# A change to a kernel

A Trainium2 kernel in raw Bass. Each change is traced through the code before it is run; then its result is given, and at the end why.

## The inputs

The reference program's inputs, by name, type and shape:

~~~text
x: float32 [4, 256, 256]
cond_1024: float32 [4, 128]
L0_cond_W3: float32 [128, 256]
L0_cond_b3: float32 [256]
L0_cond_W2: float32 [256, 256]
L0_cond_b2: float32 [256]
L0_ffn_ln_w: float32 [256]
L0_ffn_ff_ln_w: float32 [256]
L0_ffn_wq: float32 [256, 2048]
L0_ffn_wk: float32 [256, 512]
L0_ffn_wv: float32 [256, 512]
L0_ffn_wo: float32 [2048, 256]
L0_ffn_wg: float32 [256, 16]
L0_ffn_w1: float32 [16, 256, 256]
L0_ffn_w3: float32 [16, 256, 256]
L0_ffn_w2: float32 [16, 256, 256]
~~~

## The kernel

This version passes the check below.

~~~python
from contextlib import ExitStack
import numpy as np
import concourse.bass as bass
from concourse import mybir
from concourse.alu_op_type import AluOpType as ALU
F32 = mybir.dt.float32
F32R = mybir.dt.float32r
BF16 = mybir.dt.bfloat16
ACT = mybir.ActivationFunctionType
X = mybir.AxisListType.X
P = 128
B, S, D = 4, 256, 256
NT = B * S // P
KD = D // P
HEADS, KV, HD = 32, 8, 64
GH = HEADS // KV
E, TOPK = 16, 4
EPS = 1e-5
QKV = GH * HD + 2 * HD
ROT = (GH + 1) * HD
WQ, WO = KD * QKV, 2 * D
EW = 3 * KD * D
BIG = 3.0e38
SMALL = dict(cond=0, b3=4, ln=6, ffln=8, wg=10, ident=42)
NSMALL = 170
def build(nc, small, w3, w2c, b2, xT, xn, rope, mask, attw, expw, out):
    with ExitStack() as outer:
        def sem(name):
            return outer.enter_context(nc.semaphore(name))
        def keep(name, shape, dt=F32):
            return outer.enter_context(nc.sbuf_tensor(name, shape, dt))
        sm = keep("sm", [P, NSMALL])
        ident = sm[:, SMALL["ident"]:SMALL["ident"] + P]
        ident_bf = keep("ident_bf", [P, P], BF16)
        mask_sb = keep("mask_sb", [P, P], BF16)
        ones = keep("ones", [P, P])
        y = keep("y", [P, NT, D])
        actT_hi = keep("actT_hi", [P, KD, B * S], F32R)
        actT_lo = keep("actT_lo", [P, KD, B * S], F32R)
        ss = keep("ss", [P, 2, NT])
        var = keep("var", [P, 2, NT])
        rstd = keep("rstd", [P, 2, NT])
        nt1 = keep("nt1", [P, 2, NT])
        hn = keep("hn", [P, 2, 2, D])
        junk = keep("junk", [P, 2, D])
        exp_raw = keep("exp_raw", [P, 2, EW])
        wg_hi = keep("wg_hi", [P, KD, E], F32R)
        wg_lo = keep("wg_lo", [P, KD, E], F32R)
        gates = keep("gates", [P, NT, E])
        psum = outer.enter_context(nc.psum_tensor("psum", [P, 8, 512], F32))
        with ExitStack() as att:
            def tmp(name, shape, dt=F32):
                return att.enter_context(nc.sbuf_tensor(name, shape, dt))
            hT_hi = tmp("hT_hi", [P, KD, B * S], F32R)
            hT_lo = tmp("hT_lo", [P, KD, B * S], F32R)
            att_raw = tmp("att_raw", [P, WQ + WO])
            att_hi = tmp("att_hi", [P, 2, WQ + WO], F32R)
            att_lo = tmp("att_lo", [P, 2, WQ + WO], F32R)
            rope_sb = tmp("rope_sb", [P, 2, 2, ROT])
            xTs = tmp("xTs", [P, KD, B * S])
            xa = tmp("xa", [P, KD, B * S])
            w3_sb = tmp("w3_sb", [P, D])
            w2_raw = tmp("w2_raw", [P, KD, D])
            w2_hi = tmp("w2_hi", [P, KD, D], F32R)
            w2_lo = tmp("w2_lo", [P, KD, D], F32R)
            b2_sb = tmp("b2_sb", [1, 2, D])
            vsum = tmp("vsum", [P, B, KD])
            qemb = tmp("qemb", [P, KD, B])
            rc = tmp("rc", [P, 2, ROT])
            rs_ = tmp("rs_", [P, 2, ROT])
            rot = tmp("rot", [P, 2, ROT + HD])
            qT_hi = tmp("qT_hi", [P, 2, S], F32R)
            qT_lo = tmp("qT_lo", [P, 2, S], F32R)
            kT_hi = tmp("kT_hi", [P, S], F32R)
            kT_lo = tmp("kT_lo", [P, S], F32R)
            v_hi = tmp("v_hi", [P, B, 2, 3 * HD], F32R)
            v_lo = tmp("v_lo", [P, B, 2, 3 * HD], F32R)
            prob = tmp("prob", [P, 2, 2, 3 * P])
            pT_hi = tmp("pT_hi", [P, 2, 2, 3 * P], F32R)
            pT_lo = tmp("pT_lo", [P, 2, 2, 3 * P], F32R)
            nmax = tmp("nmax", [P, 2, 2, 2])
            rsum = tmp("rsum", [P, 2, 2, 2])
            rinv = tmp("rinv", [P, 2, 2, 2])
            oT_hi = tmp("oT_hi", [P, 2, 2, S], F32R)
            oT_lo = tmp("oT_lo", [P, 2, 2, S], F32R)
        with ExitStack() as moe:
            def etmp(name, shape, dt=F32):
                return moe.enter_context(nc.sbuf_tensor(name, shape, dt))
            exp_hi = etmp("exp_hi", [P, 2, EW], F32R)
            exp_lo = etmp("exp_lo", [P, 2, EW], F32R)
            sil = etmp("sil", [P, 2, 512])
            prod = etmp("prod", [P, 2, 512])
            aT_hi = etmp("aT_hi", [P, 2, 2, 512], F32R)
            aT_lo = etmp("aT_lo", [P, 2, 2, 512], F32R)
            x_sb = etmp("x_sb", [P, NT, D])
            logit = etmp("logit", [P, NT, E + 4])
            top = etmp("top", [P, NT, 8])
            left = etmp("left", [P, NT, E + 4])
            chosen = etmp("chosen", [P, NT, E])
            expl = etmp("expl", [P, NT, E])
            gsum = etmp("gsum", [P, NT])
        small_in = sem("small_in")
        cond_in = sem("cond_in")
        w2_in = sem("w2_in")
        x_in = [sem(f"x_in{b}") for b in range(B)]
        rope_in = sem("rope_in")
        mask_in = sem("mask_in")
        attw_in = sem("attw_in")
        expw_in = [sem("expw_in0"), sem("expw_in1")]
        xn_in = sem("xn_in")
        stored = sem("stored")
        consts_set = sem("consts_set")
        zeros_set = sem("zeros_set")
        qemb_ps = sem("qemb_ps")
        pre_dve = sem("pre_dve")
        w2h_set = sem("w2h_set")
        w2_split = sem("w2_split")
        pre_pool = sem("pre_pool")
        xq_scaled = sem("xq_scaled")
        xqh_set = sem("xqh_set")
        xql_set = sem("xql_set")
        cond_ps = sem("cond_ps")
        y_set = sem("y_set")
        sq_set = sem("sq_set")
        var_set = sem("var_set")
        std_set = sem("std_set")
        hn_set = sem("hn_set")
        hnT_ps = sem("hnT_ps")
        hh_set = sem("hh_set")
        hl_set = sem("hl_set")
        attw_split = sem("attw_split")
        attwo_split = sem("attwo_split")
        atth_set = sem("atth_set")
        proj_ps = sem("proj_ps")
        rope_mul = sem("rope_mul")
        vh_set = sem("vh_set")
        vl_set = sem("vl_set")
        rope_add = sem("rope_add")
        qkT_ps = sem("qkT_ps")
        qkh_set = sem("qkh_set")
        qkl_set = sem("qkl_set")
        score_ps = sem("score_ps")
        max_set = sem("max_set")
        exp_set = sem("exp_set")
        inv_set = sem("inv_set")
        norm_set = sem("norm_set")
        pT_ps = sem("pT_ps")
        pTh_set = sem("pTh_set")
        pTl_set = sem("pTl_set")
        pv_ps = sem("pv_ps")
        oh_set = sem("oh_set")
        ol_set = sem("ol_set")
        wo_ps = sem("wo_ps")
        x1_set = sem("x1_set")
        logit_ps = sem("logit_ps")
        logit_set = sem("logit_set")
        lshift = sem("lshift")
        lexp = sem("lexp")
        expw_split = sem("expw_split")
        exph_set = sem("exph_set")
        up1_ps = sem("up1_ps")
        up3_ps = sem("up3_ps")
        sil_set = sem("sil_set")
        prod_set = sem("prod_set")
        ah_set = sem("ah_set")
        al_set = sem("al_set")
        down_ps = sem("down_ps")
        acc_set = sem("acc_set")
        block = outer.enter_context(nc.Block())
        PJ, QO, PV = 4, 6, 7
        S_BANK, PT_BANK = 0, 2
        LAST = 4 * KV - 1
        def before(g, b):
            return (g, b - 1) if b else (g - 1, B - 1)
        def after(g, b):
            return (g, b + 1) if b < B - 1 else (g + 1, 0)
        def run_steps(eng, step):
            for b in range(B):
                step(0, b, b >= 1, b >= 2, True)
            with eng.Fori(1, KV - 1) as g:
                for b in range(B):
                    step(g, b, True, True, True)
            for b in range(B):
                step(KV - 1, b, True, True, b < B - 1)
        def wait(eng, s, count):
            if not isinstance(count, int) or count > 0:
                eng.wait_ge(s, count)
        @block.sync
        def _(sp):
            sp.dma_start(sm[:, :], small).then_inc(small_in, 16)
            sp.dma_start(w3_sb[:, :], w3).then_inc(cond_in, 16)
            xv = xT.rearrange("(k p) (b s) -> b p k s", p=P, b=B)
            for b in range(B):
                sp.dma_start(xTs[:, :, b * S:(b + 1) * S], xv[b]).then_inc(x_in[b], 16)
                if b == 0:
                    sp.dma_start(w2_raw[:, :, :], w2c.rearrange("(k p) n -> p k n", p=P)).then_inc(w2_in, 16)
                    sp.dma_start(b2_sb[:, 0, :], b2).then_inc(cond_in, 16)
                    sp.dma_start(b2_sb[:, 1, :], b2).then_inc(cond_in, 16)
            sp.dma_start(att_raw[:, :], attw[0]).then_inc(attw_in, 16)
            sp.dma_start(rope_sb[:, :, :, :], rope).then_inc(rope_in, 16)
            sp.dma_start(mask_sb[:, :], mask).then_inc(mask_in, 16)
            for e in range(2):
                sp.dma_start(exp_raw[:, e, :], expw[e]).then_inc(expw_in[e], 16)
            with sp.Fori(1, KV) as g:
                sp.wait_ge(attwo_split, g)
                sp.dma_start(att_raw[:, :], attw[g]).then_inc(attw_in, 16)
            sp.wait_ge(wo_ps, 4 * KV)
            sp.wait_ge(x1_set, 4 * KV)
            sp.dma_start(x_sb[:, :, :], xn.rearrange("(t p) d -> p t d", p=P)).then_inc(xn_in, 16)
            with sp.Fori(1, E // 2) as ep:
                for par in range(2):
                    sp.wait_ge(expw_split, 2 * ep + par - 1)
                    sp.dma_start(exp_raw[:, par, :], expw[2 * ep + par]).then_inc(expw_in[par], 16)
            ov = out.rearrange("(t p) d -> p t d", p=P)
            for c in range(4):
                sp.wait_ge(acc_set, 4 * (E - 1) + c + 1)
                sp.dma_start(ov[:, 2 * c:2 * c + 2, :], y[:, 2 * c:2 * c + 2, :]).then_inc(stored, 16)
            sp.wait_ge(stored, 64)
        @block.tensor
        def _(pe):
            def three(out_ap, sh, sl, mh, ml, start, stop):
                pe.matmul(out_ap, sh, mh, start=start, stop=False)
                pe.matmul(out_ap, sh, ml, start=False, stop=False)
                return pe.matmul(out_ap, sl, mh, start=False, stop=stop)
            pe.wait_ge(small_in, 16)
            pe.wait_ge(cond_in, 48)
            for k in range(KD):
                mm = pe.matmul(psum[:, 4, k * B:(k + 1) * B], w3_sb[:, k * P:(k + 1) * P],
                               sm[:, 0:B], start=True, stop=True)
            mm.then_inc(qemb_ps, 1)
            pe.wait_ge(w2_split, 1)
            pe.wait_ge(consts_set, 1)
            pe.wait_ge(zeros_set, 1)
            for b in range(B):
                pe.matmul(psum[:, b, :], ones[0:1, :], b2_sb[:, :, :].rearrange("p a d -> p (a d)"),
                          start=True, stop=False)
                pe.wait_ge(xql_set, b + 1)
                for t in range(2):
                    tok = slice(b * S + t * P, b * S + (t + 1) * P)
                    for k in range(KD):
                        mm = three(psum[:, b, t * D:(t + 1) * D], actT_hi[:, k, tok], actT_lo[:, k, tok],
                                   w2_hi[:, k, :], w2_lo[:, k, :], False, t == 1 and k == KD - 1)
                mm.then_inc(cond_ps, 1)
            def norm_T(n):
                b = n % B
                pe.wait_ge(hn_set, n + 1)
                for k in range(KD):
                    for t in range(2):
                        mm = pe.transpose(psum[:, 4 + b, k * S + t * P:k * S + (t + 1) * P],
                                          hn[:, n % 2, t, k * P:(k + 1) * P], ident)
                mm.then_inc(hnT_ps, 1)
            for n in range(B):
                norm_T(n)
            def proj(g, b, t):
                i = 4 * g + b
                if t == 0:
                    pe.wait_ge(attw_split, g + 1)
                    wait(pe, qkl_set, i)
                else:
                    wait(pe, vl_set, 2 * i)
                if isinstance(g, int) and g == 0:
                    pe.wait_ge(hl_set, B if b == 0 else b + 1)
                tok = slice(b * S + t * P, b * S + (t + 1) * P)
                for k in range(KD):
                    w = slice(k * QKV, (k + 1) * QKV)
                    mm = three(psum[:, PJ + t, 0:QKV], hT_hi[:, k, tok], hT_lo[:, k, tok],
                               att_hi[:, g % 2, w], att_lo[:, g % 2, w], k == 0, k == KD - 1)
                mm.then_inc(proj_ps, 1)
            def qkT(g, b):
                i = 4 * g + b
                pe.wait_ge(rope_add, i + 1)
                pe.wait_ge(vl_set, 2 * i + 2)
                wait(pe, x1_set, i - 3)
                for p in range(2):
                    for t in range(2):
                        pe.transpose(psum[:, QO, p * S + t * P:p * S + (t + 1) * P],
                                     rot[:, t, p * P:(p + 1) * P], ident)
                for t in range(2):
                    mm = pe.transpose(psum[:, PJ, t * P:(t + 1) * P], rot[:, t, 2 * P:3 * P], ident)
                mm.then_inc(qkT_ps, 1)
            def scores(g, b, p):
                i = 4 * g + b
                m = 2 * i + p
                pe.wait_ge(qkl_set, i + 1)
                wait(pe, exp_set, m)
                if isinstance(g, int) and g == 0 and b == 0 and p == 0:
                    pe.wait_ge(mask_in, 16)
                for t in range(2):
                    keys, cols = slice(0, (t + 1) * P), slice(t * P, t * P + (t + 1) * P)
                    q = slice(t * P, (t + 1) * P)
                    for n, (qs, ks) in enumerate(((qT_hi, kT_hi), (qT_hi, kT_lo), (qT_lo, kT_hi))):
                        for h in range(2):
                            r = slice(h * HD, (h + 1) * HD)
                            pe.matmul(psum[:, S_BANK + h, cols], qs[r, p, q], ks[r, keys],
                                      start=n == 0, stop=False)
                    for h in range(2):
                        mm = pe.matmul(psum[:, S_BANK + h, 2 * t * P:(2 * t + 1) * P], ident_bf[:, :],
                                       mask_sb[:, :], start=False, stop=True)
                mm.then_inc(score_ps, 1)
            def probT(g, b, p):
                m = 2 * (4 * g + b) + p
                pe.wait_ge(norm_set, m + 1)
                wait(pe, pTl_set, m)
                for h in range(2):
                    for blk in range(3):
                        mm = pe.transpose(psum[:, PT_BANK + h, blk * P:(blk + 1) * P],
                                          prob[:, p, h, blk * P:(blk + 1) * P], ident)
                mm.then_inc(pT_ps, 1)
            def value(g, b, p):
                m = 2 * (4 * g + b) + p
                pe.wait_ge(pTl_set, m + 1)
                wait(pe, ol_set, m)
                for h in range(2):
                    v = slice((1 - h) * HD, (1 - h) * HD + P)
                    for kt in range(2):
                        q = slice(kt * P, S)
                        pt = slice(2 * kt * P, 2 * kt * P + S - kt * P)
                        mm = three(psum[:, PV, q], v_hi[:, b, kt, v], v_lo[:, b, kt, v],
                                   pT_hi[:, p, h, pt], pT_lo[:, p, h, pt],
                                   h == 0 and kt == 0, h == 1 and kt == 1)
                mm.then_inc(pv_ps, 1)
            def output(g, b, later):
                i = 4 * g + b
                pe.wait_ge(ol_set, 2 * i + 2)
                pe.wait_ge(attwo_split, g + 1)
                wait(pe, x1_set, i)
                pe.wait_ge(qkl_set, later)
                for t in range(2):
                    q = slice(t * P, (t + 1) * P)
                    for p in range(2):
                        w = slice(WQ + p * D, WQ + (p + 1) * D)
                        mm = three(psum[:, QO, t * D:(t + 1) * D], oT_hi[:, b % 2, p, q], oT_lo[:, b % 2, p, q],
                                   att_hi[:, g % 2, w], att_lo[:, g % 2, w], p == 0, p == 1)
                mm.then_inc(wo_ps, 1)
            proj(0, 0, 0)
            proj(0, 0, 1)
            qkT(0, 0)
            def step(g, b, has1, has2, more):
                nxt, prv = after(g, b), before(g, b)
                scores(g, b, 0)
                if more:
                    proj(*nxt, 0)
                    proj(*nxt, 1)
                if has1:
                    probT(*prv, 1)
                    value(*prv, 0)
                scores(g, b, 1)
                if more:
                    qkT(*nxt)
                if has1:
                    value(*prv, 1)
                probT(g, b, 0)
                if has2:
                    output(*before(*prv), 4 * g + b + 1 + more)
            run_steps(pe, step)
            last = (KV - 1, B - 1)
            probT(*last, 1)
            value(*last, 0)
            value(*last, 1)
            output(*before(*last), 4 * KV)
            output(*last, 4 * KV)
            for n in range(B, 2 * B):
                norm_T(n)
            pe.wait_ge(hl_set, 2 * B)
            pe.wait_ge(pre_pool, 3)
            for tile in range(NT):
                tok = slice(tile * P, (tile + 1) * P)
                for k in range(KD):
                    three(psum[:, 0, tile * E:(tile + 1) * E], actT_hi[:, k, tok], actT_lo[:, k, tok],
                          wg_hi[:, k, :], wg_lo[:, k, :], k == 0, False)
                    mm = pe.matmul(psum[:, 0, tile * E:(tile + 1) * E], actT_lo[:, k, tok], wg_lo[:, k, :],
                                   start=False, stop=k == KD - 1)
            mm.then_inc(logit_ps, 1)
            pe.wait_ge(logit_set, 1)
            def up(e, par, hf, q):
                u = 4 * e + 2 * hf + q
                if hf == 0 and q == 0:
                    pe.wait_ge(expw_split, e + 1)
                wait(pe, prod_set, u - 1)
                tok = slice(hf * 512, (hf + 1) * 512)
                for w, s in ((0, up1_ps), (1, up3_ps)):
                    for k in range(KD):
                        c = slice((w * KD + k) * D + q * P, (w * KD + k) * D + (q + 1) * P)
                        mm = three(psum[:, 2 * q + w, :], exp_hi[:, par, c], exp_lo[:, par, c],
                                   actT_hi[:, k, tok], actT_lo[:, k, tok], k == 0, k == KD - 1)
                    mm.then_inc(s, 1)
            def down(e, par, hf):
                j = 2 * e + hf
                pe.wait_ge(al_set, 2 * j + 2)
                for c in range(2):
                    wait(pe, acc_set, 2 * j - 3 + c)
                    for tt in range(2):
                        tok = slice((2 * c + tt) * P, (2 * c + tt + 1) * P)
                        for q in range(2):
                            w = slice((2 * KD + q) * D, (2 * KD + q + 1) * D)
                            mm = three(psum[:, 4 + 2 * hf + c, tt * D:(tt + 1) * D],
                                       aT_hi[:, hf, q, tok], aT_lo[:, hf, q, tok],
                                       exp_hi[:, par, w], exp_lo[:, par, w], q == 0, q == 1)
                    mm.then_inc(down_ps, 1)
            def halves(ep, first):
                for par in range(2):
                    e = 2 * ep + par
                    for hf in range(2):
                        up(e, par, hf, 0)
                        up(e, par, hf, 1)
                        if hf:
                            down(e, par, 0)
                        elif par:
                            down(e - 1, 0, 1)
                        elif not first:
                            down(e - 1, 1, 1)
            halves(0, True)
            with pe.Fori(1, E // 2) as ep:
                halves(ep, False)
            down(E - 1, 1, 1)
        @block.scalar
        def _(act):
            act.wait_ge(w2_in, 16)
            act.activation(w2_hi[:, :, :], w2_raw[:, :, :], ACT.Copy).then_inc(w2h_set, 1)
            act.wait_ge(small_in, 16)
            act.activation(ident_bf[:, :], ident, ACT.Copy).then_inc(consts_set, 1)
            for b in range(B):
                tok = slice(b * S, (b + 1) * S)
                act.wait_ge(xq_scaled, b + 1)
                for k in range(KD):
                    ins = act.activation(actT_hi[:, k, tok], xa[:, k, tok], ACT.Copy, scale=qemb[:, k, b:b + 1])
                ins.then_inc(xqh_set, 1)
            def squares(n):
                b = n % B
                for t in range(2):
                    ins = act.activation(junk[:, t, :], y[:, 2 * b + t, :], ACT.Square,
                                         accum_out=ss[:, n // B, 2 * b + t:2 * b + t + 1])
                ins.then_inc(sq_set, 1)
            def root(n):
                b = n % B
                c = (slice(None), n // B, slice(2 * b, 2 * b + 2))
                act.wait_ge(var_set, n + 1)
                act.activation(rstd[c], var[c], ACT.Sqrt).then_inc(std_set, 1)
            def norm_hi(n):
                b = n % B
                tok = slice(b * S, (b + 1) * S)
                dst = hT_hi if n < B else actT_hi
                w = SMALL["ln"] if n < B else SMALL["ffln"]
                act.wait_ge(hnT_ps, n + 1)
                for k in range(KD):
                    ins = act.activation(dst[:, k, tok], psum[:, 4 + b, k * S:(k + 1) * S], ACT.Copy,
                                         scale=sm[:, w + k:w + k + 1])
                ins.then_inc(hh_set, 1)
            for n in range(B):
                act.wait_ge(y_set, n + 1)
                squares(n)
                root(n)
            for n in range(B):
                norm_hi(n)
            def exps(g, b, p):
                m = 2 * (4 * g + b) + p
                act.wait_ge(max_set, m + 1)
                wait(act, pT_ps, m - 1)
                for t in range(2):
                    c = slice(t * P, t * P + (t + 1) * P)
                    for h in range(2):
                        ins = act.activation(prob[:, p, h, c], psum[:, S_BANK + h, c], ACT.Exp,
                                             bias=nmax[:, p, t, h:h + 1], accum_out=rsum[:, p, t, h:h + 1])
                ins.then_inc(exp_set, 1)
            def probT_hi(g, b, p):
                m = 2 * (4 * g + b) + p
                act.wait_ge(pT_ps, m + 1)
                wait(act, pv_ps, m - 1)
                act.activation(pT_hi[:, p, :, :], psum[:, PT_BANK:PT_BANK + 2, 0:3 * P], ACT.Copy)\
                   .then_inc(pTh_set, 1)
            def value_hi(g, b, p):
                i = 4 * g + b
                act.wait_ge(pv_ps, 2 * i + p + 1)
                wait(act, wo_ps, i - 1)
                act.activation(oT_hi[:, b % 2, p, :], psum[:, PV, 0:S], ACT.Copy).then_inc(oh_set, 1)
            def qk_hi(g, b):
                i = 4 * g + b
                act.wait_ge(qkT_ps, i + 1)
                act.activation(qT_hi[:, :, :], psum[:, QO, :].rearrange("p (a s) -> p a s", a=2), ACT.Copy)
                act.activation(kT_hi[:, :], psum[:, PJ, 0:S], ACT.Copy).then_inc(qkh_set, 1)
            qk_hi(0, 0)
            def step(g, b, has1, has2, more):
                prv = before(g, b)
                exps(g, b, 0)
                if has1:
                    probT_hi(*prv, 1)
                    value_hi(*prv, 0)
                if more:
                    qk_hi(*after(g, b))
                exps(g, b, 1)
                if has1:
                    value_hi(*prv, 1)
                probT_hi(g, b, 0)
            run_steps(act, step)
            probT_hi(KV - 1, B - 1, 1)
            value_hi(KV - 1, B - 1, 0)
            value_hi(KV - 1, B - 1, 1)
            for n in range(B, 2 * B):
                act.wait_ge(x1_set, 4 * (KV - 1) + n - B + 1)
                squares(n)
                root(n)
            for n in range(B, 2 * B):
                norm_hi(n)
            act.wait_ge(lshift, 1)
            act.activation(expl[:, :, :], expl[:, :, :], ACT.Exp).then_inc(lexp, 1)
            def unit(e, hf, q):
                u = 4 * e + 2 * hf + q
                j = 2 * e + hf
                act.wait_ge(up1_ps, u + 1)
                wait(act, prod_set, u - 1)
                act.activation(sil[:, q, :], psum[:, 2 * q, :], ACT.Silu).then_inc(sil_set, 1)
                act.wait_ge(prod_set, u + 1)
                wait(act, down_ps, 2 * j - 2)
                act.activation(aT_hi[:, hf, q, :], prod[:, q, :], ACT.Copy).then_inc(ah_set, 1)
            for hf in range(2):
                for q in range(2):
                    unit(0, hf, q)
            with act.Fori(1, E) as e:
                for hf in range(2):
                    for q in range(2):
                        unit(e, hf, q)
        @block.vector
        def _(dve):
            count = [0]
            def chain(ins):
                count[0] += 1
                ins.then_inc(pre_dve, 1)
                dve.wait_ge(pre_dve, count[0])
            dve.memset(ones[:, :], 1.0).then_inc(zeros_set, 1)
            dve.memset(v_hi[:, :, :, :].bitcast(F32), 0.0).then_inc(zeros_set, 1)
            dve.memset(v_lo[:, :, :, :].bitcast(F32), 0.0).then_inc(zeros_set, 1)
            dve.wait_ge(qemb_ps, 1)
            for k in range(KD):
                chain(dve.tensor_scalar(qemb[:, k, :], psum[:, 4, k * B:(k + 1) * B],
                                        sm[:, SMALL["b3"] + k:SMALL["b3"] + k + 1], 0.0, ALU.add, ALU.max))
            for b in range(B):
                tok = slice(b * S, (b + 1) * S)
                dve.wait_ge(x_in[b], 16)
                chain(dve.tensor_reduce(vsum[:, b, :], xTs[:, :, tok], X, ALU.add))
                for k in range(KD):
                    ins = dve.tensor_scalar(xa[:, k, tok], xTs[:, k, tok], float(S), vsum[:, b, k:k + 1],
                                            ALU.mult, ALU.add)
                ins.then_inc(xq_scaled, 1)
                dve.wait_ge(xqh_set, b + 1)
                for k in range(KD):
                    ins = dve.scalar_tensor_tensor(out=actT_lo[:, k, tok], in0=xa[:, k, tok],
                                                   scalar=qemb[:, k, b:b + 1],
                                                   in1=actT_hi[:, k, tok].bitcast(F32),
                                                   op0=ALU.mult, op1=ALU.subtract)
                ins.then_inc(xql_set, 1)
            for b in range(B):
                dve.wait_ge(cond_ps, b + 1)
                dve.tensor_scalar(y[:, 2 * b:2 * b + 2, :],
                                  psum[:, b, :].rearrange("p (t d) -> p t d", t=2), 0.0, None, ALU.max)\
                   .then_inc(y_set, 1)
            def variance(n):
                b = n % B
                c = (slice(None), n // B, slice(2 * b, 2 * b + 2))
                dve.wait_ge(sq_set, n + 1)
                dve.tensor_scalar(var[c], ss[c], 1.0 / D, EPS, ALU.mult, ALU.add).then_inc(var_set, 1)
            def normed(n):
                b = n % B
                c = (slice(None), n // B, slice(2 * b, 2 * b + 2))
                dve.wait_ge(std_set, n + 1)
                chain(dve.reciprocal(rstd[c], rstd[c]))
                chain(dve.tensor_tensor(nt1[c], rstd[c], rstd[c], ALU.mult))
                chain(dve.tensor_tensor(nt1[c], nt1[c], var[c], ALU.mult))
                chain(dve.tensor_scalar(nt1[c], nt1[c], -0.5, 1.5, ALU.mult, ALU.add))
                chain(dve.tensor_tensor(rstd[c], rstd[c], nt1[c], ALU.mult))
                wait(dve, hnT_ps, n - 1)
                for t in range(2):
                    ins = dve.tensor_scalar(hn[:, n % 2, t, :], y[:, 2 * b + t, :],
                                            rstd[:, n // B, 2 * b + t:2 * b + t + 1], None, ALU.mult)
                ins.then_inc(hn_set, 1)
            def norm_lo(n):
                b = n % B
                tok = slice(b * S, (b + 1) * S)
                hi, lo = (hT_hi, hT_lo) if n < B else (actT_hi, actT_lo)
                w = SMALL["ln"] if n < B else SMALL["ffln"]
                dve.wait_ge(hh_set, n + 1)
                for k in range(KD):
                    ins = dve.scalar_tensor_tensor(out=lo[:, k, tok], in0=psum[:, 4 + b, k * S:(k + 1) * S],
                                                   scalar=sm[:, w + k:w + k + 1],
                                                   in1=hi[:, k, tok].bitcast(F32),
                                                   op0=ALU.mult, op1=ALU.subtract)
                ins.then_inc(hl_set, 1)
            for n in range(B):
                variance(n)
                normed(n)
            for n in range(B):
                norm_lo(n)
            def columns(g, b, t):
                i = 4 * g + b
                dve.wait_ge(proj_ps, 2 * i + t + 1)
                if isinstance(g, int) and g == 0 and b == 0 and t == 0:
                    dve.wait_ge(rope_in, 16)
                    dve.wait_ge(zeros_set, 3)
                wait(dve, rope_add, i)
                dve.tensor_tensor(rc[:, t, :], psum[:, PJ + t, 0:ROT], rope_sb[:, 0, t, :], ALU.mult)
                dve.tensor_tensor(rs_[:, t, :], psum[:, PJ + t, 0:ROT], rope_sb[:, 1, t, :], ALU.mult)\
                   .then_inc(rope_mul, 1)
                mid = slice(HD, 2 * HD)
                dve.tensor_copy(v_hi[:, b, t, mid], psum[:, PJ + t, ROT:QKV]).then_inc(vh_set, 1)
                dve.wait_ge(vh_set, 2 * i + t + 1)
                dve.tensor_tensor(v_lo[:, b, t, mid], psum[:, PJ + t, ROT:QKV],
                                  v_hi[:, b, t, mid].bitcast(F32), ALU.subtract).then_inc(vl_set, 1)
            def qk_lo(g, b):
                dve.wait_ge(qkh_set, 4 * g + b + 1)
                dve.tensor_tensor(qT_lo[:, :, :], psum[:, QO, :].rearrange("p (a s) -> p a s", a=2),
                                  qT_hi[:, :, :].bitcast(F32), ALU.subtract)
                dve.tensor_tensor(kT_lo[:, :], psum[:, PJ, 0:S], kT_hi[:, :].bitcast(F32), ALU.subtract)\
                   .then_inc(qkl_set, 1)
            def maxima(g, b, p):
                m = 2 * (4 * g + b) + p
                dve.wait_ge(score_ps, m + 1)
                for t in range(2):
                    ins = dve.tensor_reduce(nmax[:, p, t, :],
                                            psum[:, S_BANK:S_BANK + 2, t * P:t * P + (t + 1) * P],
                                            X, ALU.max, negate=True)
                ins.then_inc(max_set, 1)
            def inverse(g, b, p):
                dve.wait_ge(exp_set, 2 * (4 * g + b) + p + 1)
                dve.reciprocal(rinv[:, p, :, :], rsum[:, p, :, :]).then_inc(inv_set, 1)
            def probT_lo(g, b, p):
                dve.wait_ge(pTh_set, 2 * (4 * g + b) + p + 1)
                dve.tensor_tensor(pT_lo[:, p, :, :], psum[:, PT_BANK:PT_BANK + 2, 0:3 * P],
                                  pT_hi[:, p, :, :].bitcast(F32), ALU.subtract).then_inc(pTl_set, 1)
            def value_lo(g, b, p):
                dve.wait_ge(oh_set, 2 * (4 * g + b) + p + 1)
                dve.tensor_tensor(oT_lo[:, b % 2, p, :], psum[:, PV, 0:S], oT_hi[:, b % 2, p, :].bitcast(F32),
                                  ALU.subtract).then_inc(ol_set, 1)
            def residual(g, b):
                dve.wait_ge(wo_ps, 4 * g + b + 1)
                yb = y[:, 2 * b:2 * b + 2, :]
                dve.tensor_tensor(yb, psum[:, QO, :].rearrange("p (t d) -> p t d", t=2), yb, ALU.add)\
                   .then_inc(x1_set, 1)
            columns(0, 0, 0)
            columns(0, 0, 1)
            qk_lo(0, 0)
            def step(g, b, has1, has2, more):
                nxt, prv = after(g, b), before(g, b)
                maxima(g, b, 0)
                if more:
                    columns(*nxt, 0)
                    columns(*nxt, 1)
                inverse(g, b, 0)
                if has1:
                    probT_lo(*prv, 1)
                    value_lo(*prv, 0)
                maxima(g, b, 1)
                if more:
                    qk_lo(*nxt)
                inverse(g, b, 1)
                if has1:
                    value_lo(*prv, 1)
                probT_lo(g, b, 0)
                if has2:
                    residual(*before(*prv))
            run_steps(dve, step)
            probT_lo(KV - 1, B - 1, 1)
            value_lo(KV - 1, B - 1, 0)
            value_lo(KV - 1, B - 1, 1)
            residual(KV - 1, B - 2)
            residual(KV - 1, B - 1)
            for n in range(B, 2 * B):
                variance(n)
                normed(n)
            for n in range(B, 2 * B):
                norm_lo(n)
            dve.wait_ge(logit_ps, 1)
            dve.memset(logit[:, :, E:E + 4], BIG)
            lg = psum[:, 0, 0:NT * E].rearrange("p (t e) -> p t e", t=NT)
            dve.tensor_copy(logit[:, :, 0:E], lg).then_inc(logit_set, 1)
            dve.wait_ge(logit_set, 1)
            for tile in range(NT):
                ins = dve.max(top[:, tile, :], logit[:, tile, 0:E])
            chain(ins)
            chain(dve.tensor_tensor(expl[:, :, :], logit[:, :, 0:E], top[:, :, 0:1].to_broadcast([P, NT, E]),
                                    ALU.subtract))
            dve.memset(top[:, :, TOPK:8], BIG).then_inc(lshift, 1)
            dve.wait_ge(lshift, 1)
            for tile in range(NT):
                ins = dve.match_replace(left[:, tile, :], top[:, tile, :], logit[:, tile, :], -BIG)
            chain(ins)
            chain(dve.tensor_tensor(chosen[:, :, :], left[:, :, 0:E], logit[:, :, 0:E], ALU.not_equal))
            dve.wait_ge(lexp, 1)
            chain(dve.tensor_tensor(chosen[:, :, :], chosen[:, :, :], expl[:, :, :], ALU.mult))
            chain(dve.tensor_reduce(gsum[:, :], chosen[:, :, :], X, ALU.add))
            chain(dve.reciprocal(gsum[:, :], gsum[:, :]))
            chain(dve.tensor_tensor(gates[:, :, :], chosen[:, :, :], gsum[:, :, None].to_broadcast([P, NT, E]),
                                    ALU.mult))
            dve.wait_ge(xn_in, 16)
            chain(dve.tensor_tensor(y[:, :, :], y[:, :, :], x_sb[:, :, :], ALU.add))
            def product(e, hf, q):
                u = 4 * e + 2 * hf + q
                dve.wait_ge(sil_set, u + 1)
                dve.wait_ge(up3_ps, u + 1)
                wait(dve, ah_set, u - 1)
                dve.tensor_tensor(prod[:, q, :], psum[:, 2 * q + 1, :], sil[:, q, :], ALU.mult)\
                   .then_inc(prod_set, 1)
                dve.wait_ge(ah_set, u + 1)
                dve.tensor_tensor(aT_lo[:, hf, q, :], prod[:, q, :], aT_hi[:, hf, q, :].bitcast(F32),
                                  ALU.subtract).then_inc(al_set, 1)
            def accumulate(e, hf):
                j = 2 * e + hf
                for c in range(2):
                    dve.wait_ge(down_ps, 2 * j + c + 1)
                    for tt in range(2):
                        tile = 4 * hf + 2 * c + tt
                        ins = dve.scalar_tensor_tensor(out=y[:, tile, :],
                                                       in0=psum[:, 4 + 2 * hf + c, tt * D:(tt + 1) * D],
                                                       scalar=gates[:, tile, bass.ds(e, 1)], in1=y[:, tile, :],
                                                       op0=ALU.mult, op1=ALU.add)
                    ins.then_inc(acc_set, 1)
            def expert(e, first):
                for hf in range(2):
                    product(e, hf, 0)
                    product(e, hf, 1)
                    if hf:
                        accumulate(e, 0)
                    elif not first:
                        accumulate(e - 1, 1)
            expert(0, True)
            with dve.Fori(1, E) as e:
                expert(e, False)
            accumulate(E - 1, 1)
        @block.gpsimd
        def _(pool):
            n_self = [0]
            def chain(ins):
                n_self[0] += 1
                ins.then_inc(pre_pool, 1)
                pool.wait_ge(pre_pool, n_self[0])
            def times_one(dst, src, shape):
                return pool.tensor_tensor(dst, src, ones[:, 0:1].to_broadcast(shape), ALU.mult)
            pool.wait_ge(w2h_set, 1)
            pool.tensor_tensor(w2_lo[:, :, :], w2_raw[:, :, :], w2_hi[:, :, :].bitcast(F32), ALU.subtract)\
                .then_inc(w2_split, 1)
            def split(hi, lo, raw, n, hi_set, count):
                times_one(hi, raw, [P, n]).then_inc(hi_set, 1)
                pool.wait_ge(hi_set, count)
                return pool.tensor_tensor(lo, raw, hi.bitcast(F32), ALU.subtract)
            def split_proj(g):
                pool.wait_ge(attw_in, 16 * (g + 1))
                if not isinstance(g, int) or g > 1:
                    pool.wait_ge(proj_ps, 8 * (g - 1))
                split(att_hi[:, g % 2, 0:WQ], att_lo[:, g % 2, 0:WQ], att_raw[:, 0:WQ], WQ, atth_set, 2 * g + 1)\
                    .then_inc(attw_split, 1)
            def split_out(g):
                if not isinstance(g, int) or g > 1:
                    pool.wait_ge(wo_ps, 4 * (g - 1))
                split(att_hi[:, g % 2, WQ:], att_lo[:, g % 2, WQ:], att_raw[:, WQ:], WO, atth_set, 2 * g + 2)\
                    .then_inc(attwo_split, 1)
            pool.wait_ge(zeros_set, 1)
            split_proj(0)
            split_out(0)
            wg = sm[:, SMALL["wg"]:SMALL["wg"] + KD * E].rearrange("p (k e) -> p k e", k=KD)
            pool.wait_ge(small_in, 16)
            chain(times_one(wg_hi[:, 0, :], wg[:, 0, :], [P, E]))
            chain(times_one(wg_hi[:, 1, :], wg[:, 1, :], [P, E]))
            chain(pool.tensor_tensor(wg_lo[:, :, :], wg, wg_hi[:, :, :].bitcast(F32), ALU.subtract))
            def rope(g, b):
                i = 4 * g + b
                pool.wait_ge(rope_mul, 2 * i + 2)
                wait(pool, qkT_ps, i)
                c = rc[:, :, :].rearrange("p t (h a e) -> p t h a e", a=2, e=HD // 2)
                s = rs_[:, :, :].rearrange("p t (h a e) -> p t h a e", a=2, e=HD // 2)
                r = rot[:, :, :].rearrange("p t (h a e) -> p t h a e", a=2, e=HD // 2)
                for a in range(2):
                    pool.tensor_tensor(r[:, :, 0:GH + 1, a, :], c[:, :, :, a, :], s[:, :, :, 1 - a, :], ALU.add)
                for a in range(2):
                    ins = pool.tensor_tensor(r[:, :, GH + 1, a, :], c[:, :, GH, a, :], s[:, :, GH, 1 - a, :],
                                             ALU.add)
                ins.then_inc(rope_add, 1)
            def normalise(g, b, p):
                pool.wait_ge(inv_set, 2 * (4 * g + b) + p + 1)
                for t in range(2):
                    w = (t + 1) * P
                    pr = prob[:, p, :, t * P:t * P + w]
                    ins = pool.tensor_tensor(pr, pr, rinv[:, p, t, :, None].to_broadcast([P, 2, w]), ALU.mult)
                ins.then_inc(norm_set, 1)
            rope(0, 0)
            def step(g, b, has1, has2, more):
                if more:
                    rope(*after(g, b))
                normalise(g, b, 0)
                normalise(g, b, 1)
                if not (isinstance(g, int) and g == KV - 1):
                    if b == 1:
                        split_proj(g + 1)
                    elif b == 2:
                        split_out(g + 1)
            run_steps(pool, step)
            def split_exp(e, par):
                pool.wait_ge(expw_in[par], 16 * (e // 2 + 1) if isinstance(e, int) else 8 * (e - par) + 16)
                wait(pool, down_ps, 4 * (e - 1))
                times_one(exp_hi[:, par, :], exp_raw[:, par, :], [P, EW]).then_inc(exph_set, 1)
                pool.wait_ge(exph_set, e + 1)
                pool.tensor_tensor(exp_lo[:, par, :], exp_raw[:, par, :], exp_hi[:, par, :].bitcast(F32),
                                   ALU.subtract).then_inc(expw_split, 1)
            pool.wait_ge(wo_ps, 4 * KV)
            pool.wait_ge(x1_set, 4 * KV)
            split_exp(0, 0)
            split_exp(1, 1)
            with pool.Fori(1, E // 2) as ep:
                for par in range(2):
                    split_exp(2 * ep + par, par)
def kernel(x, cond_1024, L0_cond_W3, L0_cond_b3, L0_cond_W2, L0_cond_b2, L0_ffn_ln_w, L0_ffn_ff_ln_w,
           L0_ffn_wq, L0_ffn_wk, L0_ffn_wv, L0_ffn_wo, L0_ffn_wg, L0_ffn_w1, L0_ffn_w3, L0_ffn_w2):
    import ml_dtypes
    import concourse.bacc as _bacc
    from concourse.bass_utils import run_bass_kernel_spmd as _run
    def a(v):
        return np.asarray(v)
    def cols(v):
        return a(v).reshape(KD, P).T
    def rows(w):
        w = a(w)
        return w.reshape(-1, P, w.shape[-1]).transpose(1, 0, 2)
    xf = a(x).reshape(B * S, D)
    small = np.concatenate([a(cond_1024).T, cols(L0_cond_b3), cols(L0_ffn_ln_w), cols(L0_ffn_ff_ln_w),
                            rows(L0_ffn_wg).reshape(P, KD * E), np.eye(P, dtype=np.float32)], axis=1)
    wq = rows(L0_ffn_wq).reshape(P, KD, KV, GH * HD)
    wk = rows(L0_ffn_wk).reshape(P, KD, KV, HD)
    wv = rows(L0_ffn_wv).reshape(P, KD, KV, HD)
    qkv = np.concatenate([wq, wk, wv], axis=3).transpose(2, 0, 1, 3).reshape(KV, P, WQ)
    wo = a(L0_ffn_wo).reshape(KV, 2, P, D).transpose(0, 2, 1, 3).reshape(KV, P, WO)
    attw = np.concatenate([qkv, wo], axis=2)
    expw = np.stack([a(w).reshape(E, KD, P, D).transpose(0, 2, 1, 3) for w in (L0_ffn_w1, L0_ffn_w3, L0_ffn_w2)],
                    axis=2).reshape(E, P, EW)
    half = HD // 2
    inv = (np.float32(1.0) / np.float32(150000.0) ** (np.arange(half, dtype=np.float32) / np.float32(half)))
    ang = np.arange(S, dtype=np.float32)[:, None] * inv.astype(np.float32)
    cos, sin = np.cos(ang), np.sin(ang)
    scale = np.array([HD ** -0.5] * GH + [1.0], np.float32)[None, :, None, None]
    tab = np.stack([np.stack([cos, cos], 1)[:, None] * scale, np.stack([sin, -sin], 1)[:, None] * scale])
    rope = tab.astype(np.float32).reshape(2, 2, P, ROT).transpose(2, 0, 1, 3)
    mask = np.triu(np.full((P, P), -1e30, np.float32), 1).astype(ml_dtypes.bfloat16)
    data = dict(small=small, w3=a(L0_cond_W3), w2c=a(L0_cond_W2), b2=a(L0_cond_b2).reshape(1, D), xT=xf.T,
                xn=xf, rope=rope, mask=mask, attw=attw, expw=expw)
    nc = _bacc.Bacc("TRN2", target_bir_lowering=False, num_devices=1)
    arrays, args = {}, {}
    for name, v in data.items():
        v = np.ascontiguousarray(v)
        arrays["in_" + name] = v
        args[name] = nc.dram_tensor("in_" + name, v.shape, mybir.dt.from_np(v.dtype), kind="ExternalInput").ap()
    res = nc.dram_tensor("res", (B * S, D), F32, kind="ExternalOutput").ap()
    build(nc, out=res, **args)
    r = _run(nc, [arrays], core_ids=[0])
    return r.results[0]["res"].reshape(B, S, D)
~~~

## The check

Each version is built for the chip and then run in the instruction-level simulator with its race detector on. The run must end, and the outputs must be finite and agree with the reference within bounds. A version can fail by a data race, a semaphore race, a deadlock, NaN or inf, wrong values, a read of memory that it has not written, or a refusal by the build. The simulator fills memory that was never written with NaN and refuses most reads of bytes that still belong to an earlier tile.

## Change 1, to the kernel above

~~~diff
--- before.py
+++ after.py
@@ -73,8 +73,8 @@
             qT_lo = tmp("qT_lo", [P, 2, S], F32R)
             kT_hi = tmp("kT_hi", [P, S], F32R)
             kT_lo = tmp("kT_lo", [P, S], F32R)
-            v_hi = tmp("v_hi", [P, B, 2, 3 * HD], F32R)
-            v_lo = tmp("v_lo", [P, B, 2, 3 * HD], F32R)
+            v_hi = tmp("v_hi", [P, 2, 2, 2, HD], F32R)
+            v_lo = tmp("v_lo", [P, 2, 2, 2, HD], F32R)
             prob = tmp("prob", [P, 2, 2, 3 * P])
             pT_hi = tmp("pT_hi", [P, 2, 2, 3 * P], F32R)
             pT_lo = tmp("pT_lo", [P, 2, 2, 3 * P], F32R)
@@ -110,7 +110,7 @@
         xn_in = sem("xn_in")
         stored = sem("stored")
         consts_set = sem("consts_set")
-        zeros_set = sem("zeros_set")
+        ones_set = sem("ones_set")
         qemb_ps = sem("qemb_ps")
         pre_dve = sem("pre_dve")
         w2h_set = sem("w2h_set")
@@ -230,7 +230,7 @@
             mm.then_inc(qemb_ps, 1)
             pe.wait_ge(w2_split, 1)
             pe.wait_ge(consts_set, 1)
-            pe.wait_ge(zeros_set, 1)
+            pe.wait_ge(ones_set, 1)
             for b in range(B):
                 pe.matmul(psum[:, b, :], ones[0:1, :], b2_sb[:, :, :].rearrange("p a d -> p (a d)"),
                           start=True, stop=False)
@@ -310,14 +310,13 @@
                 m = 2 * (4 * g + b) + p
                 pe.wait_ge(pTl_set, m + 1)
                 wait(pe, ol_set, m)
-                for h in range(2):
-                    v = slice((1 - h) * HD, (1 - h) * HD + P)
-                    for kt in range(2):
-                        q = slice(kt * P, S)
-                        pt = slice(2 * kt * P, 2 * kt * P + S - kt * P)
-                        mm = three(psum[:, PV, q], v_hi[:, b, kt, v], v_lo[:, b, kt, v],
-                                   pT_hi[:, p, h, pt], pT_lo[:, p, h, pt],
-                                   h == 0 and kt == 0, h == 1 and kt == 1)
+                pv = psum[:, PV, :].rearrange("p (h s) -> p h s", h=2)
+                for kt in range(2):
+                    pt = slice(2 * kt * P, 2 * kt * P + S - kt * P)
+                    mm = three(pv[:, :, kt * P:S],
+                               v_hi[:, b % 2, kt, :, :].rearrange("p a e -> p (a e)"),
+                               v_lo[:, b % 2, kt, :, :].rearrange("p a e -> p (a e)"),
+                               pT_hi[:, p, :, pt], pT_lo[:, p, :, pt], kt == 0, kt == 1)
                 mm.then_inc(pv_ps, 1)
             def output(g, b, later):
                 i = 4 * g + b
@@ -472,7 +471,10 @@
                 i = 4 * g + b
                 act.wait_ge(pv_ps, 2 * i + p + 1)
                 wait(act, wo_ps, i - 1)
-                act.activation(oT_hi[:, b % 2, p, :], psum[:, PV, 0:S], ACT.Copy).then_inc(oh_set, 1)
+                for h in range(2):
+                    r = slice(h * HD, (h + 1) * HD)
+                    ins = act.activation(oT_hi[r, b % 2, p, :], psum[r, PV, h * S:(h + 1) * S], ACT.Copy)
+                ins.then_inc(oh_set, 1)
             def qk_hi(g, b):
                 i = 4 * g + b
                 act.wait_ge(qkT_ps, i + 1)
@@ -526,9 +528,7 @@
                 count[0] += 1
                 ins.then_inc(pre_dve, 1)
                 dve.wait_ge(pre_dve, count[0])
-            dve.memset(ones[:, :], 1.0).then_inc(zeros_set, 1)
-            dve.memset(v_hi[:, :, :, :].bitcast(F32), 0.0).then_inc(zeros_set, 1)
-            dve.memset(v_lo[:, :, :, :].bitcast(F32), 0.0).then_inc(zeros_set, 1)
+            dve.memset(ones[:, :], 1.0).then_inc(ones_set, 1)
             dve.wait_ge(qemb_ps, 1)
             for k in range(KD):
                 chain(dve.tensor_scalar(qemb[:, k, :], psum[:, 4, k * B:(k + 1) * B],
@@ -594,16 +594,16 @@
                 dve.wait_ge(proj_ps, 2 * i + t + 1)
                 if isinstance(g, int) and g == 0 and b == 0 and t == 0:
                     dve.wait_ge(rope_in, 16)
-                    dve.wait_ge(zeros_set, 3)
                 wait(dve, rope_add, i)
                 dve.tensor_tensor(rc[:, t, :], psum[:, PJ + t, 0:ROT], rope_sb[:, 0, t, :], ALU.mult)
                 dve.tensor_tensor(rs_[:, t, :], psum[:, PJ + t, 0:ROT], rope_sb[:, 1, t, :], ALU.mult)\
                    .then_inc(rope_mul, 1)
-                mid = slice(HD, 2 * HD)
-                dve.tensor_copy(v_hi[:, b, t, mid], psum[:, PJ + t, ROT:QKV]).then_inc(vh_set, 1)
+                val = psum[:, PJ + t, None, ROT:QKV].to_broadcast([P, 2, HD])
+                wait(dve, pv_ps, 2 * i - 2)
+                dve.tensor_copy(v_hi[:, b % 2, t, :, :], val).then_inc(vh_set, 1)
                 dve.wait_ge(vh_set, 2 * i + t + 1)
-                dve.tensor_tensor(v_lo[:, b, t, mid], psum[:, PJ + t, ROT:QKV],
-                                  v_hi[:, b, t, mid].bitcast(F32), ALU.subtract).then_inc(vl_set, 1)
+                dve.tensor_tensor(v_lo[:, b % 2, t, :, :], val, v_hi[:, b % 2, t, :, :].bitcast(F32),
+                                  ALU.subtract).then_inc(vl_set, 1)
             def qk_lo(g, b):
                 dve.wait_ge(qkh_set, 4 * g + b + 1)
                 dve.tensor_tensor(qT_lo[:, :, :], psum[:, QO, :].rearrange("p (a s) -> p a s", a=2),
@@ -627,8 +627,11 @@
                                   pT_hi[:, p, :, :].bitcast(F32), ALU.subtract).then_inc(pTl_set, 1)
             def value_lo(g, b, p):
                 dve.wait_ge(oh_set, 2 * (4 * g + b) + p + 1)
-                dve.tensor_tensor(oT_lo[:, b % 2, p, :], psum[:, PV, 0:S], oT_hi[:, b % 2, p, :].bitcast(F32),
-                                  ALU.subtract).then_inc(ol_set, 1)
+                for h in range(2):
+                    r = slice(h * HD, (h + 1) * HD)
+                    ins = dve.tensor_tensor(oT_lo[r, b % 2, p, :], psum[r, PV, h * S:(h + 1) * S],
+                                            oT_hi[r, b % 2, p, :].bitcast(F32), ALU.subtract)
+                ins.then_inc(ol_set, 1)
             def residual(g, b):
                 dve.wait_ge(wo_ps, 4 * g + b + 1)
                 yb = y[:, 2 * b:2 * b + 2, :]
@@ -751,7 +754,7 @@
                     pool.wait_ge(wo_ps, 4 * (g - 1))
                 split(att_hi[:, g % 2, WQ:], att_lo[:, g % 2, WQ:], att_raw[:, WQ:], WO, atth_set, 2 * g + 2)\
                     .then_inc(attwo_split, 1)
-            pool.wait_ge(zeros_set, 1)
+            pool.wait_ge(ones_set, 1)
             split_proj(0)
             split_out(0)
             wg = sm[:, SMALL["wg"]:SMALL["wg"] + KD * E].rearrange("p (k e) -> p k e", k=KD)
~~~

### Trace

1. The diff, in order.
 - `v_hi`, `v_lo`: shape from `[P, B, 2, 3 * HD]` to `[P, 2, 2, 2, HD]`, two batch slots instead of four, the value columns stored twice.
 - `zeros_set` becomes `ones_set`, with the waits on PE and Pool.
 - `value`: one group over both heads, kt = 0 and 1, into bank 7 (`PV`), 512 columns.
 - `value_hi` (ACT): two copies by partition half.
 - DVE preamble: the two memsets of `v_hi`/`v_lo` are gone.
 - `columns` (DVE): `zeros_set` wait gone, broadcast source `val`, new `wait(dve, pv_ps, 2 * i - 2)`, slot `b % 2`.
 - `value_lo` (DVE): two subtractions by partition half.

2. Sizes. The old row of `v_hi` is 4*2*192*4 = 6144 bytes, the new one 2*2*2*64*4 = 2048 bytes. SBUF use shrinks by 8192 bytes per partition over both tensors, so space is not in question.

3. `ones_set`. One increment comes from `dve.memset(ones[:, :], 1.0)`. PE and Pool both wait for 1. The old `zeros_set` value 3 was awaited only by the removed line in `columns`. Does anything still need zeros? The new `v_hi[:, b % 2, t, :, :]` write covers all 2*64 elements of slot and tile, and `value` reads exactly `[b % 2, kt, :, :]`, written by `columns` for t = 0 and t = 1. No unwritten byte is read, so the removed memsets leave no gap.

4. Operands of `value`. The stationary operand is `[P, 128]`, contiguous after the rearrange. For kt = 0 the moving operand is `pT_hi[:, p, :, 0:256]`, 2 by 256 = 512 columns, and the output `pv[:, :, 0:256]` is also 512. For kt = 1, `pt` is 256:384, 2 by 128 columns, output `pv[:, :, 128:256]`. Both stay in one 2 KiB bank, which the Trainium skill's PSUM page gives as the limit of one matmul output. `start` is set only on the first matmul of kt = 0, which covers the whole bank. The later matmuls accumulate where bits are set. This is legal.

5. Values. The stationary columns 0:64 and 64:128 hold the same V, so each output half-partition block holds V^T P for the head of its column half. `value_hi` takes partitions 0:64 from columns 0:256 (head 0) and 64:128 from columns 256:512 (head 1). The old code put head 0 at partitions 0:64, since its slice began at 64 and the filled middle was 64:128. The layout agrees. Partition starts 0 and 64 match between the PSUM input, `oT_hi` and `oT_lo`, so no operand crosses quadrants.

6. `val` is `psum[:, PJ + t, None, ROT:QKV]`, 1 by 64, broadcast to 2 by 64. DVE may read PSUM, and the subtraction has one PSUM and one SBUF input. The copy and the subtraction are separated by `dve.wait_ge(vh_set, 2 * i + t + 1)`. This closes.

7. `value_hi` and `value_lo` completion. Each increments only after its second half. ACT and DVE queues are strict FIFO by the skill, and each instruction's increment fires on its own completion. The two halves have equal size, and the increment follows the later one on the same engine. PE's next write of bank 7 waits for `ol_set`, and `value_lo` follows `oh_set`.

8. Slot reuse. Is the old V still being read when a slot is overwritten? `columns` for index i writes slot i % 2, last used by i - 2. `value(j, p)` makes `pv_ps` equal to 2j + p + 1, so the last reader of i - 2 gives 2(i - 2) + 2 = 2i - 2. The new wait has exactly that count, so the overwrite is guarded.

9. Can that wait be met where it stands? DVE `step` for index i runs `maxima(i,0)`, then `columns(i+1, 0)`, `columns(i+1, 1)`. The wait becomes `pv_ps >= 2(i+1) - 2 = 2i`, the completion of `value(i-1, 1)`. PE `step` for i runs `scores(i,0)`, `proj(i+1,0)`, `proj(i+1,1)`, `probT(i-1,1)`, `value(i-1,0)`, `scores(i,1)`, `qkT(i+1)`, and only then `value(i-1,1)`. The place of `qkT` needs following with numbers.

10. First trips. Prologue, i = 0: the count is -2, skipped by `wait`. Step (0,0): `columns(0,1,*)` has i = 1, count 0, skipped. PE in step (0,0) has `has1` false, so no `value` runs and `pv_ps` is 0. `qkT(0,1)` gets `rope_add` 2 and `vl_set` 4, then `probT(0,0,0)` runs.

11. Step (0,1), DVE: `maxima(0,1,0)` passes. `columns(0,2,0)` has i = 2. It passes `proj_ps >= 5` and `rope_add >= 2`, writes `rc` and `rs_`, and raises `rope_mul` to 5. Next it waits for `pv_ps >= 2`.

12. Step (0,1), PE: `scores(0,1,0)`, `proj(0,2,0)` (increment 5) and `proj(0,2,1)`, whose wait is `vl_set >= 4`, already met. `probT(0,0,1)` and `value(0,0,0)` follow; the latter needs `pTl_set >= 1`, raised at the end of DVE step (0,0). `pv_ps` is now 1. `scores(0,1,1)` needs `exp_set >= 3`, met from `max_set` 3. Then `qkT(0,2)` waits for `rope_add >= 3` and `vl_set >= 6`.

13. Who raises these? `rope(0,2)` on Pool waits for `rope_mul >= 6`, and the sixth increment is in `columns(0,2,1)`, behind the blocked DVE wait. `vl_set` is 4 and its next two increments are also behind it. `value(0,0,1)`, which would make `pv_ps` 2, is behind `qkT(0,2)` on PE. Is there another increment of `pv_ps`? Only `mm.then_inc(pv_ps, 1)` in `value` raises it. The cycle is closed: DVE waits for PE at `pv_ps` 2, and PE waits for DVE directly through `vl_set` and through Pool.

14. Does anything fail before that? Up to this point each V slot is written once and read on PE only by `value(0,0,0)` in slot 0, and the bank 7 reader `value_hi(0,0,0)` runs after `pv_ps` 1 with PE not writing bank 7 again. No race or bad read turns up in the prefix.

15. Weighing. The new operands look legal, and the values, the initialisation and the slot guard hold. The guard sits ahead of work that its own producer requires, in the first step with `has1`, whatever the timing. The forecast is a hang in step (0,1), with DVE held at `pv_ps` 1 of 2.

Verdict before the run: it deadlocks (chance of passing: 2 in 100).

### Result

The version deadlocked.

~~~text
DeadlockException: Deadlock detected!
simulate(): machine quiescent with 9 timeline(s) still parked — deadlock:
  Core 0: PL waits for DVE, DVE waits for PE, PE waits for PL.
  The program has branches, so an instruction said to be still to come may never run.
  Core 0: PL is stuck at I-3787 (EventSemaphore, just before kernel.py:773): rope_mul (Sem137) is 5 and must be >= 6. DVE I-2978 (TensorTensor, kernel.py:599) would add 1, but comes 4 instructions after I-2972, where DVE is stuck; 18 more instructions would add to it.
  Core 0: DVE is stuck at I-2972 (TensorCopy, kernel.py:603): pv_ps (Sem152) is 1 and must be >= 2. PE I-375 (Matmult, kernel.py:224) would add 1, but comes 13 instructions after I-361, where PE is stuck; 22 more instructions would add to it.
  Core 0: PE is stuck at I-361 (EventSemaphore, just before kernel.py:276): rope_add (Sem140) is 2 and must be >= 3. PL I-3791 (TensorTensor, kernel.py:775) would add 1, but comes 4 instructions after I-3787, where PL is stuck; 9 more instructions would add to it.
  Core 0: ACT is stuck at I-2309 (Activation, kernel.py:481): qkT_ps (Sem141) is 2 and must be >= 3. PE I-367 (Matmult, kernel.py:279) would add 1, but comes 6 instructions after I-361, where PE is stuck; 9 more instructions would add to it.
  Core 0: SP is stuck at I-4064 (FusedRegOps, just bef
~~~

## Trying a fix

Steps 11 to 13 found this: the message's `rope_mul` 5 of 6, `pv_ps` 1 of 2 and `rope_add` 2 of 3 are that cycle. V of three batches must coexist, so a repair needs more slots; four, indexed by `b`, fit the loop.

~~~diff
--- before.py
+++ after.py
@@ -74,6 +74,6 @@
             kT_hi = tmp("kT_hi", [P, S], F32R)
             kT_lo = tmp("kT_lo", [P, S], F32R)
-            v_hi = tmp("v_hi", [P, 2, 2, 2, HD], F32R)
-            v_lo = tmp("v_lo", [P, 2, 2, 2, HD], F32R)
+            v_hi = tmp("v_hi", [P, B, 2, 2, HD], F32R)
+            v_lo = tmp("v_lo", [P, B, 2, 2, HD], F32R)
             prob = tmp("prob", [P, 2, 2, 3 * P])
             pT_hi = tmp("pT_hi", [P, 2, 2, 3 * P], F32R)
@@ -315,6 +315,6 @@
                     pt = slice(2 * kt * P, 2 * kt * P + S - kt * P)
                     mm = three(pv[:, :, kt * P:S],
-                               v_hi[:, b % 2, kt, :, :].rearrange("p a e -> p (a e)"),
-                               v_lo[:, b % 2, kt, :, :].rearrange("p a e -> p (a e)"),
+                               v_hi[:, b, kt, :, :].rearrange("p a e -> p (a e)"),
+                               v_lo[:, b, kt, :, :].rearrange("p a e -> p (a e)"),
                                pT_hi[:, p, :, pt], pT_lo[:, p, :, pt], kt == 0, kt == 1)
                 mm.then_inc(pv_ps, 1)
@@ -600,8 +600,8 @@
                    .then_inc(rope_mul, 1)
                 val = psum[:, PJ + t, None, ROT:QKV].to_broadcast([P, 2, HD])
-                wait(dve, pv_ps, 2 * i - 2)
-                dve.tensor_copy(v_hi[:, b % 2, t, :, :], val).then_inc(vh_set, 1)
+                wait(dve, pv_ps, 2 * i - 6)
+                dve.tensor_copy(v_hi[:, b, t, :, :], val).then_inc(vh_set, 1)
                 dve.wait_ge(vh_set, 2 * i + t + 1)
-                dve.tensor_tensor(v_lo[:, b % 2, t, :, :], val, v_hi[:, b % 2, t, :, :].bitcast(F32),
+                dve.tensor_tensor(v_lo[:, b, t, :, :], val, v_hi[:, b, t, :, :].bitcast(F32),
                                   ALU.subtract).then_inc(vl_set, 1)
             def qk_lo(g, b):
~~~

Slot `b` was last read by `value(i - 4, 1)`, which brings `pv_ps` to 2i - 6. `columns(i + 1, t)` in step i then waits for 2i - 4, raised by PE in step i - 2, so the cycle opens. Each V tensor takes 4096 bytes per partition, still below 6144. The joined head group and duplicated columns remain. The risk is a fault beyond step (0,1), above all in `value` with kt = 1 or in the loop's counts; none is apparent. Chance of passing: 92 in 100.

The patched version passed the check.

The run confirms that four slots let the check finish; the patched version was not run on a chip. It cures the cycle but gives up the two-slot part, halving the saving to 4096 bytes per partition. "so a repair needs more slots" holds only for the printed engine order.

## Why change 1 failed

The code decides: engines meet waits in program order, and only `value` increments `pv_ps`. Before the change, `columns` for i+1 overwrote i-3, and DVE had already passed `value_lo` of i-2, behind `pv_ps` 2i-2. That protection returns, making the kept wait for 2i-4 redundant. A chip would hang as well: the Trainium skill's page on debugging hangs lists unsatisfiable semaphore waits as a cause; not run there.

The trace in hindsight. Steps 9 and 11 to 13 decided it and hold. Step 5 has one false remark, "no operand crosses quadrants": each 64-partition half spans two 32-partition quadrants. What holds is that the paired starts, 0 and 64, agree. The pass of the patched version, which keeps the one-group `value` and the half copies, bears out in the simulator what steps 3 to 7 say of initialisation, legality and layout. Step 8's guard count is right for two slots, but the result shows only that the wait cannot be met where it stands.

To carry over. When a buffer in a software-pipelined kernel gains a reuse wait, place that wait in the writer's program order and check that neither the last reader's own waits nor any wait ahead of it on its engine needs, directly or through other engines, an increment that the writer's engine issues only after the reuse wait.
